# Reworked edge-index prefetch and segment-cut loading in the three-pass graph kernel

A Trainium2 kernel in raw Bass, reviewed for correctness before it was run.

## The reference

~~~python
import numpy as np
import jax
import jax.numpy as jnp
def _softmax(x, axis=-1):
    return jax.nn.softmax(x, axis=axis)
def _gelu(x):
    return jax.nn.gelu(x, approximate=True)
def _silu(x):
    return jax.nn.silu(x)
def _sigmoid(x):
    return jax.nn.sigmoid(x)
def _layernorm(x, axis=-1, eps=1e-05):
    m = jnp.mean(x, axis=axis, keepdims=True)
    v = jnp.var(x, axis=axis, keepdims=True)
    return (x - m) / jnp.sqrt(v + eps)
def _scatter_add(tgt, idx, src, axis=0):
    return tgt.at[idx].add(src)
def _segment_sum(src, seg, n):
    return jax.ops.segment_sum(src, seg, n)
kernel_name = 'mk_gnn_resnorm_d2_gnn_r8_599f3b'
def setup_inputs(seed: int=0):
    np.random.seed(seed)
    _w = jnp.asarray
    def _rec_inputs():
        import jax
        import jax.numpy as jnp
        _gk = jax.random.key(seed)
        x = -0.0005121 + 1.001 * jax.random.normal(jax.random.fold_in(_gk, 1), (12500, 64), jnp.float32)
        src = jax.random.randint(jax.random.fold_in(_gk, 2), (200000,), 0, 12500, jnp.int32)
        dst = jax.random.randint(jax.random.fold_in(_gk, 3), (200000,), 0, 12500, jnp.int32)
        _o = jnp.argsort(dst, stable=True)
        src = src[_o]
        dst = dst[_o]
        return (x, src, dst)
    x, src, dst = _rec_inputs()
    def _L0_gnn_setup():
        import jax, jax.numpy as jnp
        import numpy as np
        N, E, D, H = (6250, 100000, 64, 4)
        NEG_SLOPE = 0.2
        EPS = 1e-16
        def _gat(x, src, dst, W, att_src, att_dst, bias, n):
            xw = (x @ W).reshape(n, H, D)
            a_src = jnp.einsum('nhc,hc->nh', xw, att_src)
            a_dst = jnp.einsum('nhc,hc->nh', xw, att_dst)
            logits = jax.nn.leaky_relu(a_src[src] + a_dst[dst], NEG_SLOPE)
            m = jax.ops.segment_max(logits, dst, num_segments=n)
            ex = jnp.exp(logits - m[dst])
            s = jax.ops.segment_sum(ex, dst, num_segments=n)
            alpha = ex / (s[dst] + EPS)
            msg = xw[src] * alpha[..., None]
            out = jax.ops.segment_sum(msg, dst, num_segments=n)
            return out.mean(axis=1) + bias
        key = jax.random.key(seed)
        ks = jax.random.split(key, 16)
        sc = 1.0 / np.sqrt(D)
        inp = {'x': jax.random.normal(ks[0], (N, D), jnp.float32), 'edge_index': jax.random.randint(ks[1], (2, E), 0, N, jnp.int64)}
        for i, tag in ((2, '1'), (9, '2')):
            inp['W' + tag] = jax.random.normal(ks[i], (D, H * D), jnp.float32) * sc
            inp['att_src' + tag] = jax.random.normal(ks[i + 1], (H, D), jnp.float32) * sc
            inp['att_dst' + tag] = jax.random.normal(ks[i + 2], (H, D), jnp.float32) * sc
            inp['b' + tag] = jnp.zeros((D,), jnp.float32)
            inp['lW' + tag] = jax.random.normal(ks[i + 3], (D, D), jnp.float32) * sc
            inp['lb' + tag] = jnp.zeros((D,), jnp.float32)
        return inp
    _L0_gnn_all = _L0_gnn_setup()
    _L0_gnn_in = {k: v for k, v in _L0_gnn_all.items() if k in ('W1', 'att_src1', 'att_dst1', 'b1', 'lW1', 'lb1', 'W2', 'att_src2', 'att_dst2', 'b2', 'lW2', 'lb2')}
    del _L0_gnn_all
    def _L1_gnn_setup():
        import jax, jax.numpy as jnp
        import numpy as np
        N_NODES = 6250
        N_EDGES = 100000
        IN_C = 64
        key = jax.random.key(seed)
        ks = jax.random.split(key, 7)
        c2 = 2 * IN_C
        return {'features': jax.random.normal(ks[0], (N_NODES, IN_C), dtype=jnp.float32), 'W_lin': jax.random.normal(ks[1], (c2, c2), dtype=jnp.float32) / np.sqrt(c2), 'b_lin': jax.random.normal(ks[2], (c2,), dtype=jnp.float32) * 0.01, 'W_out': jax.random.normal(ks[3], (IN_C, c2), dtype=jnp.float32) / np.sqrt(c2), 'b_out': jax.random.normal(ks[4], (IN_C,), dtype=jnp.float32) * 0.01, 'src': jax.random.randint(ks[5], (N_EDGES,), 0, N_NODES, dtype=jnp.int32), 'dst': jax.random.randint(ks[6], (N_EDGES,), 0, N_NODES, dtype=jnp.int32)}
    _L1_gnn_all = _L1_gnn_setup()
    _L1_gnn_in = {k: v for k, v in _L1_gnn_all.items() if k in ('W_lin', 'b_lin', 'W_out', 'b_out')}
    del _L1_gnn_all
    return {'x': x, 'src': src, 'dst': dst, 'L0_gnn_W1': _L0_gnn_in['W1'], 'L0_gnn_att_src1': _L0_gnn_in['att_src1'], 'L0_gnn_att_dst1': _L0_gnn_in['att_dst1'], 'L0_gnn_b1': _L0_gnn_in['b1'], 'L0_gnn_lW1': _L0_gnn_in['lW1'], 'L0_gnn_lb1': _L0_gnn_in['lb1'], 'L0_gnn_W2': _L0_gnn_in['W2'], 'L0_gnn_att_src2': _L0_gnn_in['att_src2'], 'L0_gnn_att_dst2': _L0_gnn_in['att_dst2'], 'L0_gnn_b2': _L0_gnn_in['b2'], 'L0_gnn_lW2': _L0_gnn_in['lW2'], 'L0_gnn_lb2': _L0_gnn_in['lb2'], 'L1_gnn_W_lin': _L1_gnn_in['W_lin'], 'L1_gnn_b_lin': _L1_gnn_in['b_lin'], 'L1_gnn_W_out': _L1_gnn_in['W_out'], 'L1_gnn_b_out': _L1_gnn_in['b_out']}
def reference(x, src, dst, L0_gnn_W1, L0_gnn_att_src1, L0_gnn_att_dst1, L0_gnn_b1, L0_gnn_lW1, L0_gnn_lb1, L0_gnn_W2, L0_gnn_att_src2, L0_gnn_att_dst2, L0_gnn_b2, L0_gnn_lW2, L0_gnn_lb2, L1_gnn_W_lin, L1_gnn_b_lin, L1_gnn_W_out, L1_gnn_b_out):
    import jax
    import jax.numpy as jnp
    def _L0_gnn_ref(x, edge_index, W1, att_src1, att_dst1, b1, lW1, lb1, W2, att_src2, att_dst2, b2, lW2, lb2):
        import jax, jax.numpy as jnp
        import numpy as np
        N, E, D, H = (6250, 100000, 64, 4)
        NEG_SLOPE = 0.2
        EPS = 1e-16
        def _gat(x, src, dst, W, att_src, att_dst, bias, n):
            xw = (x @ W).reshape(n, H, D)
            a_src = jnp.einsum('nhc,hc->nh', xw, att_src)
            a_dst = jnp.einsum('nhc,hc->nh', xw, att_dst)
            logits = jax.nn.leaky_relu(a_src[src] + a_dst[dst], NEG_SLOPE)
            m = jax.ops.segment_max(logits, dst, num_segments=n)
            ex = jnp.exp(logits - m[dst])
            s = jax.ops.segment_sum(ex, dst, num_segments=n)
            alpha = ex / (s[dst] + EPS)
            msg = xw[src] * alpha[..., None]
            out = jax.ops.segment_sum(msg, dst, num_segments=n)
            return out.mean(axis=1) + bias
        src, dst = (edge_index[0], edge_index[1])
        n = x.shape[0]
        h = _gat(x, src, dst, W1, att_src1, att_dst1, b1, n) + (x @ lW1 + lb1)
        h = jax.nn.relu(h)
        out = _gat(h, src, dst, W2, att_src2, att_dst2, b2, n) + (h @ lW2 + lb2)
        return out
    def _L1_gnn_ref(features, W_lin, b_lin, W_out, b_out, src, dst):
        import jax, jax.numpy as jnp
        import numpy as np
        N_NODES = 6250
        N_EDGES = 100000
        IN_C = 64
        n_nodes = features.shape[0]
        ef = jnp.concatenate([features[src], features[dst]], axis=-1)
        att = jax.nn.relu(ef @ W_lin.T + b_lin)
        mx = jax.ops.segment_max(att, dst, num_segments=n_nodes)
        ex = jnp.exp(att - mx[dst])
        den = jax.ops.segment_sum(ex, dst, num_segments=n_nodes)
        alpha = ex / den[dst]
        new_features = jax.ops.segment_sum(alpha * ef, dst, num_segments=n_nodes)
        return new_features @ W_out.T + b_out
    edge_index = jnp.stack([src, dst])
    x = _layernorm(x + _L0_gnn_ref(x, edge_index, L0_gnn_W1, L0_gnn_att_src1, L0_gnn_att_dst1, L0_gnn_b1, L0_gnn_lW1, L0_gnn_lb1, L0_gnn_W2, L0_gnn_att_src2, L0_gnn_att_dst2, L0_gnn_b2, L0_gnn_lW2, L0_gnn_lb2), axis=-1)
    x = _layernorm(x + _L1_gnn_ref(x, L1_gnn_W_lin, L1_gnn_b_lin, L1_gnn_W_out, L1_gnn_b_out, src, dst), axis=-1)
    return x
_drawn_inputs = setup_inputs
def setup_inputs(seed=0):
    import zlib
    import numpy as np
    out = dict(_drawn_inputs(seed))
    spreads = {'L0_gnn_b1': (0.0, 0.1),
     'L0_gnn_lb1': (0.0, 0.1),
     'L0_gnn_b2': (0.0, 0.1),
     'L0_gnn_lb2': (0.0, 0.1)}
    factors = {'L0_gnn_att_dst1': 2.94,
     'L0_gnn_att_dst2': 18.5,
     'L1_gnn_b_lin': 64.0,
     'L1_gnn_b_out': 7.598}
    for name, (base, spread) in spreads.items():
        noise = np.random.default_rng([zlib.crc32(name.encode()), seed]).standard_normal(out[name].shape)
        drawn = base * np.exp(spread * noise) if base else spread * noise
        out[name] = jnp.asarray(drawn.astype(out[name].dtype))
    for name, factor in factors.items():
        out[name] = (out[name] * factor).astype(out[name].dtype)
    return out
~~~

## The kernel before

This version passed the check below.

Parts that the change does not touch are left out, as marked.

~~~python
import math
from contextlib import ExitStack
from dataclasses import dataclass
import concourse.bass as bass
from concourse import mybir
F32 = mybir.dt.float32
I32 = mybir.dt.int32
BF16 = mybir.dt.bfloat16
ALU = mybir.AluOpType
ACT = mybir.ActivationFunctionType
AX = mybir.AxisListType
P = 128
RING = 6
@dataclass(frozen=True)
class Unit:
    q: object
    s: int
    @property
    def u(self):
        return RING * self.q + self.s
    @property
    def k(self):
        return self.s % 2
    @property
    def half(self):
        return RING // 2 * self.q + self.s // 2
    def plus(self, d):
        return Unit(self.q + (self.s + d) // RING, (self.s + d) % RING)
    def below(self, u):
        return isinstance(self.q, int) and self.u < u
    def at_least(self, u):
        return isinstance(self.q, int) and self.u >= u
def unit(u):
    return Unit(u // RING, u % RING)
def build(nc, x, src, dst, W1, att_src1, att_dst1, b1, lW1, lb1, W2, att_src2, att_dst2, b2, lW2, lb2,
          W_lin, b_lin, W_out, b_out, out):
    N, D = x.shape
    E = src.shape[0]
    H = att_src1.shape[0]
    assert D == 64 and H == 4
    G = 12
    UE = G * P
    NU = -(-E // UE)
    FULL = E // UE
    LAST = E - FULL * UE
    LASTC = -(-LAST // P)
    W, HALO = 112, 48
    LO = [0, 3, 10, 16, 23, 30, 37, 44, 52, 59, 66, 74]
    HI = [13, 22, 32, 41, 50, 59, 68, 77, 85, 94, 103, 112]
    SUBS = [h - l for l, h in zip(LO, HI)]
    SUB = max(SUBS)
    THIRD = G // 3
    WIDE = [max(SUBS[THIRD * t:THIRD * t + THIRD]) for t in range(3)]
    assert NU == 131 and FULL == 130 and LASTC == 3 and HI[-1] == W
    SPAN = P + 2 * HALO
    EP = NU * UE
    NB = -(-N // P)
    NX = NB * P
    NT = N + P
    XP, XB = 112, 112
    XREST = N - XP * (XB - 1)
    assert 64 <= XREST < XP and NT >= N + W
    GW, OW = D + 1 + H, H + D
    HALF = 72
    QUAD = 32
    RUNS = P // QUAD
    RUN = UE // RUNS
    LONG = RUN + 2 * HALO
    assert RUN == QUAD * G and LONG % HALO == 0 and HALO <= 2 * QUAD <= QUAD * LASTC
    NEG = -1e30
    OUTSIDE, BEFORE = 20000, -5
    ALPHA_EPS, LN_EPS, SLOPE, DEN_MIN = 1e-16, 1e-5, 0.2, 1e-30
    XPART = 24
    XPARTS = [(e0, min(e0 + XPART, XB - 1)) for e0 in range(0, XB - 1, XPART)]
    XLOADED, XSTORED = [16, 16, 16, 48], [32, 32, 32, 96]
    XGROUPS = [(b, min(b + 6, XB)) for b in range(0, XB, 6)]
    NXG = len(XGROUPS)
    assert XPART % 6 == 0
    RAW = 3
    SPREADS = [0, RING, 36, 68, 100, NU]
    def landed(p, c, each, tail, each3=None, tail3=None):
        before = p * (each * len(range(c.s, NU, RING)) - (each - tail if (NU - 1) % RING == c.s else 0))
        if p == 2 and each3 is not None:
# ... lines 84 to 94 left out
    with ctx:
        mem, x_prep, first, prep, late, banks = [ExitStack() for _ in range(6)]
        def sb(name, shape, dt=F32):
            return mem.enter_context(nc.sbuf_tensor(name, shape, dt))
        def sb_prep(name, shape, dt=F32):
            return prep.enter_context(nc.sbuf_tensor(name, shape, dt))
        def sb_x(name, shape, dt=F32):
            return x_prep.enter_context(nc.sbuf_tensor(name, shape, dt))
        def sb_over_x(name, shape, dt=F32):
            return first.enter_context(nc.sbuf_tensor(name, shape, dt))
        def sb_late(name, shape, dt=F32):
            return late.enter_context(nc.sbuf_tensor(name, shape, dt))
        def ps(name, shape):
            return banks.enter_context(nc.psum_tensor(name, shape, F32))
        def sem(name):
            return ctx.enter_context(nc.semaphore(name))
        flag = ctx.enter_context(nc.sbuf_tensor("flag", [1, 1], I32))
        def scratch(name, shape, dt=F32):
            return nc.dram_tensor(name, shape, dt).ap()
# ... lines 114 to 179 left out
        x_prep.close()
        away = sb_over_x("away", [W, UE])
        hot_t = [sb_over_x(f"hot_t{k}", [W, UE]) for k in range(2)]
        share = sb_over_x("share", [P, G, H, SUB])
        most = sb_over_x("most", [P, 2 * LONG])
        over = sb_over_x("over", [P, G, D])
        logit3 = sb_over_x("logit3", [P, G, D])
        near = sb_over_x("near", [P, G, D])
        prob3 = [sb_over_x(f"prob3{k}", [P, G, 2 * D]) for k in range(2)]
        cut3 = [sb_over_x(f"cut3{k}", [P, 2 * LONG + 1], BF16) for k in range(2)]
        row_out = [sb_over_x(f"row_out{k}", [W, D]) for k in range(2)]
        sb_over_x("rest_of_x", [P, 1040])
        rows = sb_over_x("rows", [P, RING * G * 2 * D])
        src_i = sb_prep("src_i", [P, UE], I32)
        src_f = sb_prep("src_f", [P, UE])
        srct_i = sb_prep("srct_i", [LASTC, UE], I32)
        srct_f = sb_prep("srct_f", [LASTC, UE])
        DW = P + UE + 50
        dst_i = sb_prep("dst_i", [P, DW], I32)
# ... lines 199 to 235 left out
        SMAX = H + H * (D + 1)
# ... lines 237 to 440 left out
        TAIL = NU - 4
# ... lines 442 to 452 left out
        NCH = -(-E // P)
        GB = NX // P
        CH = (H, H, D)
        SW = (H * (D + 1), H * (D + 1), 2 * D)
# ... lines 457 to 519 left out
        def general_vector(dve):
# ... lines 521 to 527 left out
            def chunk(p, c):
# ... lines 529 to 566 left out
                dve.wait_ge(g_reduced, done + ch // H)
                nc.vector.tensor_tensor(g_sum[:, 0:ch], g_most[:, 0:ch], g_held[:, 0:ch], ALU.max).then_inc(g_most_ready, 1)
                dve.wait_ge(g_most_ready, n + 1)
                nc.vector.tensor_tensor(g_power[:, 0, 0:ch], g_held[:, 0:ch], g_sum[:, 0:ch], ALU.subtract)\
# ... lines 571 to 593 left out
            def block_row(p, b):
# ... lines 595 to 601 left out
                else:
                    nc.vector.tensor_scalar(g_den[:, :], g_sum[:, 2 * D:3 * D], DEN_MIN, None, ALU.max).then_inc(g_den_ready, 2)
                w = H if p < 2 else D
                dve.wait_ge(g_den_ready, 2 * n + 2)
# ... lines 606 to 614 left out
                if p == 0:
                    nc.vector.tensor_tensor(g_pre[:, :], bank_s[:, 0:D], g_own[:, H:OW], ALU.add).then_inc(g_pre_ready, 1)
                    dve.wait_ge(g_pre_ready, n + 1)
                    nc.vector.tensor_scalar(g_row[:, 0:D], g_pre[:, :], 0.0, None, ALU.max).then_inc(g_row_made, 1)
                    dve.wait_ge(g_extra, n + 1)
                    nc.vector.tensor_copy(g_row[:, D + 1:GW], bank_c[:, 0:H]).then_inc(g_row_part, 1)
# ... lines 621 to 680 left out
        def general_tensor(pe):
            pe.wait_ge(g_cleared, 16 * 3 * GB)
            for p in range(3):
                ch, sw = CH[p], SW[p]
                with pe.Fori(0, NCH) as c:
# ... lines 686 to 691 left out
                    for k in range(ch // H):
                        if k:
                            pe.wait_ge(g_reduced, done + k)
                        for h in range(H):
                            i = H * k + h
# ... lines 697 to 722 left out
                        nc.tensor.matmul(bank_c[:, 0:w], turned[:, :], w_row[:, :], start=True, stop=True).then_inc(g_extra, 1)
                    else:
                        nc.tensor.matmul(bank_s[:, 0:D], turned[:, :], w_last[:, :], start=True, stop=True)\
                            .then_inc(g_mixed, 1)
        general = (general_sync, general_gpsimd, general_vector, general_scalar, general_tensor)
        block = ctx.enter_context(nc.Block())
        def loads(p, c):
            return 16 * c.half + 16 * (p * len(range(c.k, NU, 2)) + 1)
        def cuts_loaded(p, c):
            each = 16 * (RUNS if p == 2 else 2)
            return each * c.half + each + 32 * p * len(range(c.k, NU, 2))
        @block.sync
        def _(sp):
            sp.dma_start(src_i[:, :], src[0:P * UE].rearrange("(p e) -> p e", p=P)).then_inc(src_in, 16)
            sp.wait_ge(cleared, 1)
            sp.dma_start(srct_i[0:2, :], src[P * UE:FULL * UE].rearrange("(p e) -> p e", p=2)).then_inc(src_in, 16)
            sp.dma_start(srct_i[2:3, 0:LAST], src[FULL * UE:E].rearrange("(p e) -> p e", p=1)).then_inc(src_in, 16)
            sp.dma_start(dst_i[0:1, P:DW], dst[0:DW - P].rearrange("(p e) -> p e", p=1)).then_inc(dst_in, 16)
            for q0, q1 in ((1, 113), (113, P)):
                sp.dma_start(dst_i[q0:q1, :], bass.AP(dst.tensor, q0 * UE - P, [[UE, q1 - q0], [1, DW]])).then_inc(dst_in, 16)
            sp.wait_ge(cleared, 2)
            sp.dma_start(dstt_i[0:2, :], bass.AP(dst.tensor, P * UE - P, [[UE, 2], [1, DW]])).then_inc(dst_in, 16)
            sp.dma_start(dstt_i[2:3, 0:P + LAST], dst[FULL * UE - P:E].rearrange("(p e) -> p e", p=1)).then_inc(dst_in, 16)
            sp.dma_start(dstl_i[:, :], dst[FULL * UE:E].rearrange("(p e) -> p e", p=1)).then_inc(dst_in, 16)
            x_rows = x[0:XP * (XB - 1), :].rearrange("(p b) c -> p (b c)", p=XP)
            for k, (e0, e1) in enumerate(XPARTS):
                sp.dma_start(x_in_sb[:, e0 * D:e1 * D], x_rows[:, e0 * D:e1 * D]).then_inc(x_moved[min(k, len(XLOADED) - 1)], 16)
            sp.wait_ge(cleared, 4)
            sp.dma_start(x_in_sb[0:XREST, (XB - 1) * D:XB * D], x[XP * (XB - 1):N, :]).then_inc(x_moved[-1], 16)
            sp.dma_start(base_i[0:1, 0:NU], bass.AP(dst.tensor, 0, [[0, 1], [UE, NU]])).then_inc(base_in, 16)
            sp.dma_start(end_i[:, :], bass.AP(dst.tensor, (FULL - 1) * UE, [[0, P], [UE, 2]])).then_inc(base_in, 16)
            sp.wait_ge(cleared, 5)
            sp.dma_start(cut_row[0:HALO].rearrange("(p e) -> p e", p=1), pad_b[0:1, 0:HALO]).then_inc(cut_out, 16)
            sp.dma_start(cut_row[HALO + EP:HALO + EP + 64].rearrange("(p e) -> p e", p=1), pad_b[0:1, 0:64])\
                .then_inc(cut_out, 16)
            sp.wait_ge(prep_step, 9)
            for t in range(3):
                sp.dma_start(tab[t][N:NT, :], zeros[0:NT - N, 0:tab[t].shape[1]]).then_inc(table1_out, 16)
            sp.dma_start(w_in[1][:, :], W2).then_inc(weights_in, 16)
            for k, a in enumerate((att_src2, att_dst2)):
                sp.dma_start(att_in[1][k][:, :], a.rearrange("h c -> (h c)").partition_broadcast(D)).then_inc(weights_in, 16)
            sp.dma_start(w_next[0:D, 2 * H:2 * H + D], lW2).then_inc(weights_in, 16)
            sp.dma_start(w_next[D:D + 1, 2 * H:2 * H + D], lb2.rearrange("(a c) -> a c", a=1)).then_inc(weights_in, 16)
# ... lines 766 to 772 left out
            sp.wait_ge(rel_made, 2)
            sp.dma_start(rel_row[0:P * UE].rearrange("(p e) -> p e", p=P), rel_b[:, :]).then_inc(rel_out, 16)
            sp.dma_start(rel_row[P * UE:EP].rearrange("(p e) -> p e", p=LASTC), relt_b[:, :]).then_inc(rel_out, 16)
            sp.wait_ge(rel_made, 4)
            sp.dma_start(cut_row[HALO:HALO + P * UE].rearrange("(p e) -> p e", p=P), cut_b[:, :]).then_inc(cut_out, 16)
            sp.dma_start(cut_row[HALO + P * UE:HALO + EP].rearrange("(p e) -> p e", p=LASTC), cutt_b[:, :])\
                .then_inc(cut_out, 16)
# ... lines 780 to 784 left out
            spread_cuts(0)
            sp.wait_ge(rel_out, 32)
            sp.wait_ge(base_in, 36)
            tab_rows = tab[0][0:XP * (XB - 1), :].rearrange("(p b) c -> p b c", p=XP)
            for k, (e0, e1) in enumerate(XPARTS):
                done = len([g for g in XGROUPS if g[0] < e1])
                sp.wait_ge(coef_kept, 2 * done)
                sp.wait_ge(x_kept, done)
                half = k % 2 * XPART
                sp.dma_start(tab_rows[:, e0:e1, :], x_tab[:, half:half + e1 - e0, :]).then_inc(x_moved[min(k, len(XLOADED) - 1)], 16)
            sp.dma_start(tab[0][XP * (XB - 1):N, :], x_tab[0:XREST, half + XB - 1 - e0, :]).then_inc(x_moved[min(k, len(XLOADED) - 1)], 16)
            def copy_dst():
                sp.wait_ge(cleared, 7)
                sp.dma_start(dst_pad[P:P + E].rearrange("(q e) -> q e", e=1250), dst.rearrange("(q e) -> q e", e=1250))\
                    .then_inc(dst_copied, 16)
                sp.dma_start(dst_pad[P + E:P + EP + 64].rearrange("(p e) -> p e", p=P), pad_i[:, 0:10])\
                    .then_inc(dst_copied, 16)
                sp.dma_start(dst_pad[0:P].rearrange("(p e) -> p e", p=P), pad_i[:, 10:11]).then_inc(dst_copied, 16)
            def fetch_edges(p, c):
                k = c.k
                e = P * chunks(c)
                sp.dma_start(rel_t[k][:, 0:e], (rel_row if p < 2 else rel_runs)[bass.ds(UE * c.u, e)].partition_broadcast(W))\
                    .then_inc(rel_in[k], 16)
            def fetch_cuts(p, c):
                k = c.k
                run_len, span = run_of(c)
                if p < 2:
                    r = chunks(c) * H
                    sp.dma_start(cut[k][0:r, :], cut_rep.rearrange("c h e -> (c h) e")[bass.ds(G * H * c.u, r), :])\
                        .then_inc(cut_in[k], 32)
                else:
                    for i in range(RUNS):
                        run = cut_row[bass.ds(UE * c.u + run_len * i, 1)]
                        sp.dma_start(cut3[k][QUAD * i:QUAD * i + QUAD, 0:2 * span].rearrange("p (j e) -> p j e", j=2),
                                     bass.AP(cut_row.tensor, run.offset, [[0, QUAD], [0, 2], [1, span]]))\
                            .then_inc(cut_in[k], 16)
            def fetch_own(p, c):
                at = base_of(c)
                if p < 2:
                    sp.dma_start(own[c.s][:, :], tab[p][bass.ds(at, W), :]).then_inc(own_in[c.s], 32)
                else:
                    sp.dma_start(own3[c.s][:, :], tab[2][bass.ds(at, W), 0:2 * D]).then_inc(own_in[c.s], 32)
            def base_of(c):
                return sp.value_load(base_i[0:1, bass.ds(c.u, 1)], min_val=0, max_val=N - 1)
            def store(p, c):
                n, k = NU * p + c.u, c.k
                if p == 2 and c.at_least(FULL - 1):
                    return
                sp.wait_ge(row_kept_v, n + 1)
                if p < 2:
                    sp.wait_ge(row_kept_a, n + 1)
                sp.sem_inc(go, 1)
                if not (p == 0 and c.below(1)):
                    sp.wait_ge(row_stored, 32 * n)
                    sp.sem_inc(go, 1)
                if p < 2:
                    at = base_of(c)
                    sp.dma_start(tab[p + 1][bass.ds(at, W), :], (row if p == 0 else row3)[k][:, :]).then_inc(row_stored, 32)
                else:
                    low_at = sp.value_load(low_i[0:1, bass.ds(c.u, 1)], min_val=0, max_val=N - W)
                    sp.dma_start(out[bass.ds(low_at, W), :], row_out[k][:, :]).then_inc(row_stored, 32)
            for p in range(3):
                if p == 2:
                    sp.wait_ge(rel_spread, 16 * NU)
                for u in range(2):
                    fetch_edges(p, unit(u))
                    if p == 0 and u == 0:
                        sp.wait_ge(cut_spread, 16)
                    fetch_cuts(p, unit(u))
                if p == 0:
                    sp.wait_ge(table1_out, 48)
                    for k in range(len(XLOADED)):
                        sp.wait_ge(x_moved[k], XSTORED[k])
                        sp.sem_inc(go, 1)
                for u in range(RING):
                    fetch_own(p, unit(u))
                for u in range(2, 4):
                    sp.wait_ge(hot_t_ready, NU * p + u - 1)
                    sp.sem_inc(go, 1)
                    fetch_edges(p, unit(u))
                sp.wait_ge(most_ready, NU * p + 1)
                sp.sem_inc(go, 1)
                fetch_cuts(p, unit(2))
                for c in units(sp):
                    n = NU * p + c.u
                    if p == 1:
                        run = rel_row[bass.ds(UE * c.u, 1)].offset
                        sp.dma_start(bass.AP(rel_runs.tensor, run, [[P, chunks(c)], [QUAD, RUNS], [1, QUAD]]),
                                     bass.AP(rel_row.tensor, run, [[QUAD, chunks(c)], [run_of(c)[0], RUNS], [1, QUAD]]))\
                            .then_inc(rel_spread, 16)
                    if not c.at_least(NU - 4):
                        sp.wait_ge(hot_t_ready, n + 3)
                        sp.sem_inc(go, 1)
                        fetch_edges(p, c.plus(4))
                    if not c.at_least(NU - 3):
                        sp.wait_ge(most_ready, n + 2)
                        sp.sem_inc(go, 1)
                        if p == 0 and c.below(4) and c.at_least(3):
                            sp.wait_ge(cut_spread, 16 * (len(SPREADS) - 1))
                        fetch_cuts(p, c.plus(3))
                    if p == 0 and c.below(3):
                        for i in range(2 * c.u + 1, min(2 * c.u + 3, len(SPREADS) - 1)):
                            spread_cuts(i)
# ... lines 888 to 953 left out
        def _(dve):
# ... lines 955 to 959 left out
            nc.vector.memset(x_in_sb[64:XP, (XB - 1) * D:XB * D], 0.0).then_inc(cleared, 1)
            nc.vector.memset(pad_b[:, :], NEG).then_inc(cleared, 1)
            nc.vector.memset(pad_i[:, 0:10], OUTSIDE).then_inc(cleared, 1)
            nc.vector.memset(pad_i[:, 10:11], BEFORE).then_inc(cleared, 1)
# ... lines 964 to 1020 left out
            dve.wait_ge(prep_step, 63)
            nc.vector.tensor_scalar(cut_b[:, :], step_f[:, :], NEG, None, ALU.mult).then_inc(rel_made, 1)
            nc.vector.tensor_scalar(cutt_b[:, :], stept_f[:, :], NEG, None, ALU.mult).then_inc(rel_made, 1)
            dve.wait_ge(base_in, 32)
            nc.vector.memset(base_i[0:1, 0:1], 0).then_inc(base_in, 1)
            nc.vector.memset(base_i[0:1, NU:NU + 1], N).then_inc(base_in, 1)
            dve.wait_ge(base_in, 34)
            nc.vector.tensor_copy(base_row[:, :], base_i[:, :]).then_inc(base_in, 1)
            dve.wait_ge(base_in, 35)
            nc.vector.tensor_scalar(low_i[:, :], base_row[:, :], float(N - W), None, ALU.min).then_inc(base_in, 1)
            nc.vector.tensor_copy(end_f[:, :], end_i[:, :]).then_inc(prep_step, 1)
            dve.wait_ge(prep_step, 64)
# ... lines 1033 to 1086 left out
            for n_p, rel, at, col in ((P, rel_f, dst_f, 0), (2, relt_f, dstt_f, 3)):
# ... lines 1088 to 1091 left out
                nc.vector.tensor_tensor(apart[0:n_p, :], at[0:n_p, P + HALO:P + HALO + UE], at[0:n_p, P:P + UE],
                                        ALU.subtract).then_inc(test_step, 1)
                dve.wait_ge(test_step, done + 3)
                nc.vector.tensor_scalar(chunk_lo[0:n_p, :], chunk_lo[0:n_p, :], 0.0, None, ALU.is_lt, ALU.add,
                                        accum_out=outside[0:n_p, col:col + 1]).then_inc(test_step, 1)
                nc.vector.tensor_scalar(chunk_hi[0:n_p, :], chunk_hi[0:n_p, :], -0.5, None, ALU.is_gt, ALU.add,
                                        accum_out=outside[0:n_p, col + 1:col + 2]).then_inc(test_step, 1)
                nc.vector.tensor_scalar(apart[0:n_p, :], apart[0:n_p, :], 0.5, None, ALU.is_lt, ALU.add,
                                        accum_out=outside[0:n_p, col + 2:col + 3]).then_inc(test_step, 1)
                dve.wait_ge(test_step, done + 6)
                done += 6
            first_l = dstl_f[0:1, 0:1]
# ... lines 1104 to 1146 left out
            def runs_of_edges():
                for i in range(RUNS):
                    for k in range(RUNS):
                        to, at = slice(QUAD * i, QUAD * i + QUAD), slice(QUAD * k, QUAD * k + QUAD)
                        cs, js = slice(k, G, RUNS), slice(G // RUNS * i, G // RUNS * i + G // RUNS)
                        nc.vector.tensor_copy(idx_run[to, 0:FULL, cs], idx_all[at, 0:FULL, js]).then_inc(runs_made, 1)
                        nc.vector.tensor_tensor(rel_run[to, 0:FULL, cs], rel_all[at, 0:FULL, js],
                                                lo_c[at, js].unsqueeze(1).to_broadcast([QUAD, FULL, G // RUNS]), ALU.add)\
                            .then_inc(runs_made, 1)
                nc.vector.memset(prev_run[0:P - QUAD, :, :], 0.0).then_inc(runs_made, 1)
                for k in range(2):
                    nc.vector.memset(cut3[k][:, 2 * LONG:2 * LONG + 1], NEG).then_inc(runs_made, 1)
                for k in range(2):
                    at = P - 2 * QUAD + QUAD * k
                    nc.vector.tensor_copy(prev_run[P - QUAD:P, k, :], prev_all[at:at + QUAD, :]).then_inc(runs_made, 1)
            def segment_most(p, n, c, rows_used, cuts, values, running, span, start):
                dve.wait_ge(cut_in[c.k], cuts_loaded(p, c))
                nc.vector.tensor_tensor_scan(running[:, 0:span], cuts[0:rows_used, 0:span], values, NEG,
                                             ALU.add, ALU.max).then_inc(upto_ready, 1)
                dve.wait_ge(upto_ready, n + 1)
                nc.vector.tensor_tensor_scan(most[0:rows_used, span - 1:start - 1:-1],
                                             cuts[0:rows_used, span:start:-1],
                                             running[:, span - 1:start - 1:-1], NEG,
                                             ALU.add, ALU.max).then_inc(most_ready, 1)
            def first_most(p, c):
                dve.wait_ge(front_ready, NU * p + c.u + 1)
                r = chunks(c) * H
                segment_most(p, NU * p + c.u, c, r, cut[c.k], front[0:r, :], upto[0:r, :], SPAN, HALO)
            def logits(n, c):
                m = chunks(c)
                w = 2 * m * H
                dve.wait_ge(added_ready, n + 1)
                nc.vector.tensor_reduce(a_dst[:, 0:m * H], own_at[:, 0:m, :, :].rearrange("p j i h -> p j h i"), AX.X, ALU.add)\
                    .then_inc(leaky_step, 1)
                dve.wait_ge(leaky_step, 4 * n + 1)
                nc.vector.tensor_tensor(added[:, 0:m, :, :], added[:, 0:m, :, :],
                                        a_dst[:, 0:m * H].rearrange("p (j h) -> p j h", h=H).unsqueeze(2)
# ... lines 1184 to 1186 left out
                dve.wait_ge(leaky_step, 4 * n + 3)
                nc.vector.tensor_tensor(leaky[:, 0:w], fifth[:, 0:w], added_flat[:, 0:w], ALU.max).then_inc(leaky_step, 1)
                dve.wait_ge(leaky_step, 4 * n + 4)
                both = leaky[:, 0:w].rearrange("p (j k h) -> p j k h", k=2, h=H)
                nc.vector.tensor_tensor(logit[:, 0:w // 2].rearrange("p (j h) -> p j h", h=H), both[:, :, 0, :], both[:, :, 1, :],
                                        ALU.subtract).then_inc(logit_ready, 1)
            def split_own(p, c, step):
                n, k = NU * p + c.u, c.k
                at, left = own[c.s][:, 0:H], parts_left[:, :]
                if step == 0:
                    dve.wait_ge(own_in[c.s], landed(p, c, 2, 2))
                    nc.vector.tensor_copy(parts[k][:, 0:H], at).then_inc(own_split, 1)
                    return
                dve.wait_ge(own_split, 4 * n + step)
                if step == 1:
                    nc.vector.tensor_tensor(left, at, parts[k][:, 0:H], ALU.subtract).then_inc(own_split, 1)
                elif step == 2:
                    nc.vector.tensor_copy(parts[k][:, H:2 * H], left).then_inc(own_split, 1)
                else:
                    nc.vector.tensor_tensor(parts[k][:, 2 * H:3 * H], left, parts[k][:, H:2 * H], ALU.subtract)\
                        .then_inc(own_split, 1)
            def shares(n, c):
                to, to_prev = share_of(c)
                if not (isinstance(n, int) and n == 0):
                    dve.wait_ge(sums_ready, n - 1 if c.at_least(NU - 1) else n)
                if not c.below(1):
                    nc.vector.tensor_scalar(to_prev[:, :], prob[1 - c.k][:, G - 1, :], prev_all[:, bass.ds(c.u, 1)],
# ... lines 1214 to 1346 left out
            def edge_means(m):
                dve.wait_ge(sums_ready, 2 * NU + m + 1)
                nc.vector.tensor_scalar(low[:, :], summed3[D:2 * D, :], DEN_MIN, None, ALU.max).then_inc(low_step, 1)
                dve.wait_ge(low_step, 2 * m + 1)
                nc.vector.reciprocal(low[:, :], low[:, :]).then_inc(low_step, 1)
# ... lines 1352 to 1380 left out
            def last_most(c):
                at, m = G * c.s, chunks(c)
                run_len, span = run_of(c)
                turned_e = ps_t[:, 0:2 * span]
                dve.wait_ge(beside_kept, c.u + 1)
                nc.vector.transpose(turned_e.rearrange("p (j e) -> p j e", j=2)[:, :, HALO:HALO + run_len]
                                    .rearrange("p j (c b) -> p c j b", b=QUAD),
                                    rows_e[:, at:at + m, D:2 * D].rearrange("p c (j a) -> p c j a", a=QUAD))\
                    .then_inc(body_turned, 1)
                dve.wait_ge(body_turned, c.u + 1)
                segment_most(2, 2 * NU + c.u, c, P, cut3[c.k], turned_e, turned_e, 2 * span, HALO)
                dve.wait_ge(most_ready, 2 * NU + c.u + 1)
                both = most[:, 0:2 * span].rearrange("p (j e) -> p j e", j=2)
                nc.vector.transpose(back[:, 0:m, :].rearrange("p c (j a) -> p c j a", a=QUAD),
                                    both[:, :, HALO:HALO + run_len].rearrange("p j (c b) -> p c j b", b=QUAD))\
                    .then_inc(back_ready, 1)
            def with_own(c):
                at, m = G * c.s, chunks(c)
                dve.wait_ge(own3_ready, c.u + 1)
                if not c.below(2):
# ... lines 1401 to 1415 left out
            for c in units(dve):
# ... lines 1417 to 1419 left out
                nc.vector.scalar_tensor_tensor(out=logit3[:, 0:m, :], in0=near[:, 0:m, :], scalar=0.0, in1=middle[:, 0:m, :],
                                               op0=ALU.max, op1=ALU.subtract).then_inc(logit_ready, 1)
                if not c.at_least(NU - 1):
                    turn_stops(c.plus(1))
# ... lines 1424 to 1450 left out
        def _(act):
            for i in range(2):
                act.dma_start(w_in[0][D * i:D * i + D, :], W1).then_inc(weights1_in, 16)
            for k, a in enumerate((att_src1, att_dst1)):
                act.dma_start(att_in[0][k][:, :], a.rearrange("h c -> (h c)").partition_broadcast(2 * D))\
                    .then_inc(weights1_in, 16)
            act.dma_start(x_bias[:, H:OW], b1.partition_broadcast(XP)).then_inc(weights1_in, 16)
            act.dma_start(x_bias2[:, :], lb1.partition_broadcast(XP)).then_inc(weights1_in, 16)
            act.wait_ge(prep_step, 2)
            for i in range(2):
# ... lines 1461 to 1494 left out
            def one_hots_turned(p, c):
                n, k = NU * p + c.u, c.k
                act.wait_ge(rel_in[k], loads(p, c))
                if not (p == 0 and c.below(1)):
                    act.wait_ge(hot_t_ready, n)
                e = P * chunks(c)
                nc.scalar.activation(away[:, 0:e], rel_t[k][:, 0:e], ACT.Abs, bias=minus_row[0:W, 0:1]).then_inc(away_ready, 1)
                act.wait_ge(away_ready, n + 1)
                nc.scalar.activation((hot_b if p < 2 else hot_t)[k][:, 0:e], away[:, 0:e], ACT.Relu, bias=ones[0:W, 0:1], scale=-1.0)\
                    .then_inc(hot_t_ready, 1)
            def strip_of(p, c):
                n, at = NU * p + c.u, G * c.s
                a_src = rows_g[:, :, D + 1:GW]
                act.wait_ge(rows_in[c.s], rest_landed(p, c))
                act.wait_ge(first_in[c.s], first_landed(p, c))
                if not (p == 0 and c.below(1)):
                    act.wait_ge(strip_used, n)
                if not c.below(1):
                    before = G * c.plus(-1).s + G - 1
                    nc.scalar.activation(strip[:, 0, :], a_src[:, before, :], ACT.Copy).then_inc(strip_ready, 1)
# ... lines 1515 to 1542 left out
            def last_runs(c):
                for i in range(RUNS):
                    j, k = (LASTC * i + c) // RUNS, (LASTC * i + c) % RUNS
                    to, at = slice(QUAD * i, QUAD * i + QUAD), slice(QUAD * k, QUAD * k + QUAD)
                    nc.scalar.activation(idx_run[to, FULL, c:c + 1], idx_all[at, FULL, j:j + 1], ACT.Copy).then_inc(runs_made, 1)
                    nc.scalar.activation(rel_run[to, FULL, c:c + 1], rel_all[at, FULL, j:j + 1], ACT.Identity,
                                         bias=lo_c[at, j:j + 1]).then_inc(runs_made, 1)
            def raise_logits(p, c):
                act.wait_ge(logit_ready, NU * p + c.u + 1)
# ... lines 1552 to 1571 left out
                for r in range(3 * u, 3 * u + 3):
                    act.wait_ge(x_turned, NXG + r + 1)
                    if r >= 2:
                        act.wait_ge(coef_made, NXG + r - 1)
                    nc.scalar.activation(raw_t[r % 2], bank_t[0:D, 512 * (r % 2):512 * (r % 2) + 4 * P], ACT.Copy)\
                        .then_inc(x_copied, 1)
                act.wait_ge(coef_made, NXG + 3 * u + 3)
                nc.scalar.activation(rows_g[:, G * u:G * u + G, D + 1:GW],
                                     raw_bank[u][:, 0:G * H].rearrange("p (j h) -> p j h", h=H), ACT.Copy).then_inc(x_kept, 1)
            for p in range(2):
                for u in range(0 if p else RAW, RING):
                    stage_indices(p, unit(u))
                if p == 0:
                    for u in range(RAW):
                        raw_coefs(u)
                one_hots_turned(p, unit(0))
                one_hots_turned(p, unit(1))
                strip_of(p, unit(0))
                raise_logits(p, unit(0))
# ... lines 1591 to 1653 left out
                        of = c if alone else c.plus(1)
                    last = nc.scalar.activation(both[here, :, HALO + run_len:span], outer[of.s % 3][other, :, 0:HALO],
                                                ACT.Copy, scale=scale)
                last.then_inc(beside_kept, 1)
            def relu_over(c):
                act.wait_ge(added_ready, 2 * NU + c.u + 1)
                m = chunks(c)
                nc.scalar.activation(middle[:, 0:m, :], over[:, 0:m, :], ACT.Relu).then_inc(over_ready, 1)
            p = 2
            act.wait_ge(runs_made, 2 * RUNS * (RUNS + LASTC) + 5)
            for u in range(RING):
                stage_indices(p, unit(u))
            one_hots_turned(p, unit(0))
            one_hots_turned(p, unit(1))
            keep_beside(unit(0))
            relu_over(unit(0))
            for c in units(act):
                n, k = NU * p + c.u, c.k
                act.wait_ge(logit_ready, n + 1)
# ... lines 1673 to 1694 left out
        def _(pe):
# ... lines 1696 to 1775 left out
            def own_part(p, c):
                n, k = NU * p + c.u, c.k
                pe.wait_ge(own_split, 4 * n + 4)
                pe.wait_ge(hot_t_ready, n + 1)
                if not (p == 0 and c.below(1)):
                    pe.wait_ge(logit_ready, n)
# ... lines 1782 to 1784 left out
            def fronts(p, c):
# ... lines 1786 to 1790 left out
                for i in range(3):
                    done = nc.tensor.transpose(fronts_of_three[0:m * H, P * i:P * i + P], cells[:, H * i:H * i + m * H],
                                               ident[:, :])
                done.then_inc(front_ready, 1)
                nc.tensor.matmul(added[:, 0:m, 0, :], ident[:, :], strip[:, 1:m + 1, :], start=False, stop=False,
                                 skip_group_check=True).then_inc(strip_used, 1)
            def mosts(n, c):
                m = chunks(c)
                pe.wait_ge(most_ready, n + 1)
                nc.tensor.matmul(added[:, 0:m, 1, :], most[0:m * H, HALO:HALO + P], ident[0:m * H, 0:m * H],
                                 start=False, stop=True, skip_group_check=True).then_inc(added_ready, 1)
            def sums_of(n, c):
# ... lines 1803 to 1812 left out
                for j in range(chunks(c)):
# ... lines 1814 to 1817 left out
                    opened = True
                done.then_inc(sums_ready, 1)
            def heads(p, n, c):
                pe.wait_ge(sums_kept, n + 1)
# ... lines 1822 to 1824 left out
                for h in range(H):
                    done = nc.tensor.matmul(mixed[:, h, :], sums_kept_in(c)[:, h, :], w_heads[p][:, h, :], start=True, stop=True)
                done.then_inc(mixed_ready, 1)
            def turn_row(p, c):
                pe.wait_ge(row_made, NU * p + c.u + 1)
# ... lines 1830 to 1934 left out
_INS = ['x', 'src', 'dst', 'L0_gnn_W1', 'L0_gnn_att_src1', 'L0_gnn_att_dst1', 'L0_gnn_b1', 'L0_gnn_lW1', 'L0_gnn_lb1',
        'L0_gnn_W2', 'L0_gnn_att_src2', 'L0_gnn_att_dst2', 'L0_gnn_b2', 'L0_gnn_lW2', 'L0_gnn_lb2',
        'L1_gnn_W_lin', 'L1_gnn_b_lin', 'L1_gnn_W_out', 'L1_gnn_b_out']
def kernel(**inputs):
# ... lines 1939 to 1943 left out
    for name in _INS:
        a = np.ascontiguousarray(inputs[name])
        arrays[f"in_{name}"] = a
        args.append(nc.dram_tensor(f"in_{name}", a.shape, mybir.dt.from_np(a.dtype), kind="ExternalInput").ap())
    shape = inputs['x'].shape
    args.append(nc.dram_tensor("out_0", shape, F32, kind="ExternalOutput").ap())
# ... lines 1950 to 1953 left out
~~~

## The change

The change takes work off the SP queue. In the edge pass, one DMA now loads a single copy of each unit's cut row for all 128 partitions, replacing four DMAs that each loaded two copies. The segment-max scan runs once per feature half over the same cuts, so `cut3` is half as wide. Edge-offset prefetches for unit u+2 are issued from ACT right after the activations that free the buffer, which removes SP's waits on `hot_t_ready`. The bounds arguments on `value_load` are dropped.

~~~diff
--- before.py
+++ after.py
@@ -185,9 +185,9 @@
         over = sb_over_x("over", [P, G, D])
         logit3 = sb_over_x("logit3", [P, G, D])
         near = sb_over_x("near", [P, G, D])
         prob3 = [sb_over_x(f"prob3{k}", [P, G, 2 * D]) for k in range(2)]
-        cut3 = [sb_over_x(f"cut3{k}", [P, 2 * LONG + 1], BF16) for k in range(2)]
+        cut3 = [sb_over_x(f"cut3{k}", [P, LONG + 1], BF16) for k in range(2)]
         row_out = [sb_over_x(f"row_out{k}", [W, D]) for k in range(2)]
         sb_over_x("rest_of_x", [P, 1040])
         rows = sb_over_x("rows", [P, RING * G * 2 * D])
         src_i = sb_prep("src_i", [P, UE], I32)
@@ -728,10 +728,13 @@
         block = ctx.enter_context(nc.Block())
         def loads(p, c):
             return 16 * c.half + 16 * (p * len(range(c.k, NU, 2)) + 1)
         def cuts_loaded(p, c):
-            each = 16 * (RUNS if p == 2 else 2)
-            return each * c.half + each + 32 * p * len(range(c.k, NU, 2))
+            return 32 * c.half + 32 + 32 * p * len(range(c.k, NU, 2))
+        def fetch_edges(eng, p, c):
+            e = P * chunks(c)
+            eng.dma_start(rel_t[c.k][:, 0:e], (rel_row if p < 2 else rel_runs)[bass.ds(UE * c.u, e)].partition_broadcast(W))\
+                .then_inc(rel_in[c.k], 16)
         @block.sync
         def _(sp):
             sp.dma_start(src_i[:, :], src[0:P * UE].rearrange("(p e) -> p e", p=P)).then_inc(src_in, 16)
             sp.wait_ge(cleared, 1)
@@ -799,34 +802,28 @@
                     .then_inc(dst_copied, 16)
                 sp.dma_start(dst_pad[P + E:P + EP + 64].rearrange("(p e) -> p e", p=P), pad_i[:, 0:10])\
                     .then_inc(dst_copied, 16)
                 sp.dma_start(dst_pad[0:P].rearrange("(p e) -> p e", p=P), pad_i[:, 10:11]).then_inc(dst_copied, 16)
-            def fetch_edges(p, c):
-                k = c.k
-                e = P * chunks(c)
-                sp.dma_start(rel_t[k][:, 0:e], (rel_row if p < 2 else rel_runs)[bass.ds(UE * c.u, e)].partition_broadcast(W))\
-                    .then_inc(rel_in[k], 16)
             def fetch_cuts(p, c):
                 k = c.k
                 run_len, span = run_of(c)
                 if p < 2:
                     r = chunks(c) * H
                     sp.dma_start(cut[k][0:r, :], cut_rep.rearrange("c h e -> (c h) e")[bass.ds(G * H * c.u, r), :])\
                         .then_inc(cut_in[k], 32)
                 else:
-                    for i in range(RUNS):
-                        run = cut_row[bass.ds(UE * c.u + run_len * i, 1)]
-                        sp.dma_start(cut3[k][QUAD * i:QUAD * i + QUAD, 0:2 * span].rearrange("p (j e) -> p j e", j=2),
-                                     bass.AP(cut_row.tensor, run.offset, [[0, QUAD], [0, 2], [1, span]]))\
-                            .then_inc(cut_in[k], 16)
+                    run = cut_row[bass.ds(UE * c.u, 1)]
+                    sp.dma_start(cut3[k][:, 0:span + 1],
+                                 bass.AP(cut_row.tensor, run.offset, [[run_len, RUNS], [0, QUAD], [1, span + 1]]))\
+                        .then_inc(cut_in[k], 32)
             def fetch_own(p, c):
                 at = base_of(c)
                 if p < 2:
                     sp.dma_start(own[c.s][:, :], tab[p][bass.ds(at, W), :]).then_inc(own_in[c.s], 32)
                 else:
                     sp.dma_start(own3[c.s][:, :], tab[2][bass.ds(at, W), 0:2 * D]).then_inc(own_in[c.s], 32)
             def base_of(c):
-                return sp.value_load(base_i[0:1, bass.ds(c.u, 1)], min_val=0, max_val=N - 1)
+                return sp.value_load(base_i[0:1, bass.ds(c.u, 1)])
             def store(p, c):
                 n, k = NU * p + c.u, c.k
                 if p == 2 and c.at_least(FULL - 1):
                     return
@@ -840,15 +837,15 @@
                 if p < 2:
                     at = base_of(c)
                     sp.dma_start(tab[p + 1][bass.ds(at, W), :], (row if p == 0 else row3)[k][:, :]).then_inc(row_stored, 32)
                 else:
-                    low_at = sp.value_load(low_i[0:1, bass.ds(c.u, 1)], min_val=0, max_val=N - W)
+                    low_at = sp.value_load(low_i[0:1, bass.ds(c.u, 1)])
                     sp.dma_start(out[bass.ds(low_at, W), :], row_out[k][:, :]).then_inc(row_stored, 32)
             for p in range(3):
                 if p == 2:
                     sp.wait_ge(rel_spread, 16 * NU)
                 for u in range(2):
-                    fetch_edges(p, unit(u))
+                    fetch_edges(sp, p, unit(u))
                     if p == 0 and u == 0:
                         sp.wait_ge(cut_spread, 16)
                     fetch_cuts(p, unit(u))
                 if p == 0:
@@ -857,12 +854,8 @@
                         sp.wait_ge(x_moved[k], XSTORED[k])
                         sp.sem_inc(go, 1)
                 for u in range(RING):
                     fetch_own(p, unit(u))
-                for u in range(2, 4):
-                    sp.wait_ge(hot_t_ready, NU * p + u - 1)
-                    sp.sem_inc(go, 1)
-                    fetch_edges(p, unit(u))
                 sp.wait_ge(most_ready, NU * p + 1)
                 sp.sem_inc(go, 1)
                 fetch_cuts(p, unit(2))
                 for c in units(sp):
@@ -871,12 +864,8 @@
                         run = rel_row[bass.ds(UE * c.u, 1)].offset
                         sp.dma_start(bass.AP(rel_runs.tensor, run, [[P, chunks(c)], [QUAD, RUNS], [1, QUAD]]),
                                      bass.AP(rel_row.tensor, run, [[QUAD, chunks(c)], [run_of(c)[0], RUNS], [1, QUAD]]))\
                             .then_inc(rel_spread, 16)
-                    if not c.at_least(NU - 4):
-                        sp.wait_ge(hot_t_ready, n + 3)
-                        sp.sem_inc(go, 1)
-                        fetch_edges(p, c.plus(4))
                     if not c.at_least(NU - 3):
                         sp.wait_ge(most_ready, n + 2)
                         sp.sem_inc(go, 1)
                         if p == 0 and c.below(4) and c.at_least(3):
@@ -1154,25 +1143,25 @@
                                                 lo_c[at, js].unsqueeze(1).to_broadcast([QUAD, FULL, G // RUNS]), ALU.add)\
                             .then_inc(runs_made, 1)
                 nc.vector.memset(prev_run[0:P - QUAD, :, :], 0.0).then_inc(runs_made, 1)
                 for k in range(2):
-                    nc.vector.memset(cut3[k][:, 2 * LONG:2 * LONG + 1], NEG).then_inc(runs_made, 1)
-                for k in range(2):
                     at = P - 2 * QUAD + QUAD * k
                     nc.vector.tensor_copy(prev_run[P - QUAD:P, k, :], prev_all[at:at + QUAD, :]).then_inc(runs_made, 1)
-            def segment_most(p, n, c, rows_used, cuts, values, running, span, start):
+            def segment_most(p, n, c, parts):
                 dve.wait_ge(cut_in[c.k], cuts_loaded(p, c))
-                nc.vector.tensor_tensor_scan(running[:, 0:span], cuts[0:rows_used, 0:span], values, NEG,
-                                             ALU.add, ALU.max).then_inc(upto_ready, 1)
+                for cuts, values, running, _ in parts:
+                    done = nc.vector.tensor_tensor_scan(running, cuts[:, 0:-1], values, NEG, ALU.add, ALU.max)
+                done.then_inc(upto_ready, 1)
                 dve.wait_ge(upto_ready, n + 1)
-                nc.vector.tensor_tensor_scan(most[0:rows_used, span - 1:start - 1:-1],
-                                             cuts[0:rows_used, span:start:-1],
-                                             running[:, span - 1:start - 1:-1], NEG,
-                                             ALU.add, ALU.max).then_inc(most_ready, 1)
+                for cuts, _, running, to in parts:
+                    span = running.shape[1]
+                    done = nc.vector.tensor_tensor_scan(to[:, span - 1:HALO - 1:-1], cuts[:, span:HALO:-1],
+                                                        running[:, span - 1:HALO - 1:-1], NEG, ALU.add, ALU.max)
+                done.then_inc(most_ready, 1)
             def first_most(p, c):
                 dve.wait_ge(front_ready, NU * p + c.u + 1)
                 r = chunks(c) * H
-                segment_most(p, NU * p + c.u, c, r, cut[c.k], front[0:r, :], upto[0:r, :], SPAN, HALO)
+                segment_most(p, NU * p + c.u, c, [(cut[c.k][0:r, :], front[0:r, :], upto[0:r, :], most[0:r, 0:SPAN])])
             def logits(n, c):
                 m = chunks(c)
                 w = 2 * m * H
                 dve.wait_ge(added_ready, n + 1)
@@ -1387,9 +1376,11 @@
                                     .rearrange("p j (c b) -> p c j b", b=QUAD),
                                     rows_e[:, at:at + m, D:2 * D].rearrange("p c (j a) -> p c j a", a=QUAD))\
                     .then_inc(body_turned, 1)
                 dve.wait_ge(body_turned, c.u + 1)
-                segment_most(2, 2 * NU + c.u, c, P, cut3[c.k], turned_e, turned_e, 2 * span, HALO)
+                halves_of = [slice(span * j, span * j + span) for j in range(2)]
+                segment_most(2, 2 * NU + c.u, c, [(cut3[c.k][:, 0:span + 1], turned_e[:, h], turned_e[:, h], most[:, h])
+                                                  for h in halves_of])
                 dve.wait_ge(most_ready, 2 * NU + c.u + 1)
                 both = most[:, 0:2 * span].rearrange("p (j e) -> p j e", j=2)
                 nc.vector.transpose(back[:, 0:m, :].rearrange("p c (j a) -> p c j a", a=QUAD),
                                     both[:, :, HALO:HALO + run_len].rearrange("p j (c b) -> p c j b", b=QUAD))\
@@ -1501,8 +1492,10 @@
                 nc.scalar.activation(away[:, 0:e], rel_t[k][:, 0:e], ACT.Abs, bias=minus_row[0:W, 0:1]).then_inc(away_ready, 1)
                 act.wait_ge(away_ready, n + 1)
                 nc.scalar.activation((hot_b if p < 2 else hot_t)[k][:, 0:e], away[:, 0:e], ACT.Relu, bias=ones[0:W, 0:1], scale=-1.0)\
                     .then_inc(hot_t_ready, 1)
+                if not c.at_least(NU - 2):
+                    fetch_edges(act, p, c.plus(2))
             def strip_of(p, c):
                 n, at = NU * p + c.u, G * c.s
                 a_src = rows_g[:, :, D + 1:GW]
                 act.wait_ge(rows_in[c.s], rest_landed(p, c))
@@ -1577,8 +1570,9 @@
                         .then_inc(x_copied, 1)
                 act.wait_ge(coef_made, NXG + 3 * u + 3)
                 nc.scalar.activation(rows_g[:, G * u:G * u + G, D + 1:GW],
                                      raw_bank[u][:, 0:G * H].rearrange("p (j h) -> p j h", h=H), ACT.Copy).then_inc(x_kept, 1)
+            act.wait_ge(rel_out, 32)
             for p in range(2):
                 for u in range(0 if p else RAW, RING):
                     stage_indices(p, unit(u))
                 if p == 0:
@@ -1659,9 +1653,10 @@
                 act.wait_ge(added_ready, 2 * NU + c.u + 1)
                 m = chunks(c)
                 nc.scalar.activation(middle[:, 0:m, :], over[:, 0:m, :], ACT.Relu).then_inc(over_ready, 1)
             p = 2
-            act.wait_ge(runs_made, 2 * RUNS * (RUNS + LASTC) + 5)
+            act.wait_ge(runs_made, 2 * RUNS * (RUNS + LASTC) + 3)
+            act.wait_ge(rel_spread, 16 * NU)
             for u in range(RING):
                 stage_indices(p, unit(u))
             one_hots_turned(p, unit(0))
             one_hots_turned(p, unit(1))
~~~

## The check

The check is the build for the chip, then a run in the instruction-level simulator with its race detector on. The run must end, and the outputs must be finite and agree with the reference within bounds. The ways it can end:

A. it passes
B. a data race: two accesses to the same memory (SBUF, PSUM or DRAM) that nothing orders, a PSUM bank conflict among them
C. a semaphore race: a wait that different increments can meet, or an increment or clear that is not ordered with a wait and can change what the wait sees
D. deadlock or hang: instructions wait on each other for ever, whether the build finds the cycle, the simulator stops, or the run times out
E. NaN or inf turns up in an output or on the way
F. wrong values: finite, but they differ from the reference by more than the check allows
G. a read of memory that was never written or still holds another tile's data, or an access out of bounds
H. the build refuses the kernel: no space, an operand or instruction that the hardware rules do not allow, or a check of the builder such as low-precision accumulation
I. the chip stops the program with an error

## The review, before the run

**SBUF layout (least trusted).** `cut3` lies in the `sb_over_x` stack, which reuses the space freed by `x_prep.close()`. Below it come `row_out`, the filler `sb_over_x("rest_of_x", [P, 1040])` and then `rows`. The filler's name and place say that `rows` must start past the end of the x-preparation buffers. The first RAW=3 units fill `rows` while x is still being prepared.

Floats per partition in front of `rows`, without `cut3`:
- `away` 1536, `hot_t` 3072, `share` 12·4·38 = 1824, `most` 960
- `over`, `logit3` and `near` 2304, `prob3` 3072, `row_out` 128, filler 1040
- total 13936

The old `cut3` pair added 961, or 976 if padded to 32 bytes. The new pair adds 481 or 496. So `rows` moves down by 480 floats, from about 14900 to about 14420, and the filler is unchanged.

On the other side, `x_in_sb` takes XB·D = 7168. `x_tab` holds 48 blocks of a table row. If that row is OW+GW = 137 wide, it takes 6576, which makes 13744 together. Two turned-x buffers of three 112-column pairs add at least 672, giving 14416. `x_bias` (68) and `x_bias2` (64), or 512-wide turned buffers, push the sum past 14432 while still fitting the old limit. The declarations are not shown. Unless x preparation holds almost nothing else, its last buffers now share bytes with unit 0 of `rows`. Gathers into `rows` and x-preparation accesses have no wait between them, because they were disjoint before.

**ACT prefetch.** `fetch_edges(act, p, c.plus(2))` overwrites `rel_t[c.k]`, which the Abs activation reads. The ordering is `act.wait_ge(away_ready, n + 1)`, placed before Relu. It holds if the wait blocks ACT's sequencer. Whether it would still hold if the wait rode only on the Relu engine instruction is not settled here. This is a second, smaller race risk.

**`rel_in` counts.** SP loads units 0 and 1, and ACT loads 2 to 130 because the guard is `NU - 2`. That is one load of 16 per unit, and each parity has at most one in flight. The next pass's SP loads follow the final stores as before. Sources are covered by `act.wait_ge(rel_out, 32)` and `act.wait_ge(rel_spread, 16 * NU)`.

**`cut_in` counts.** Every pass now adds 32 per load, which matches `32 * c.half + 32 + 32 * p * len(...)`. Reuse is still gated by `most_ready` n+2.

**Cut addressing.** Partition 32i+q reads from offset UE·u + run_len·i, which is right for both halves. The largest index is 199680+288+192 = 200160, inside `cut_row`. Column `span` is loaded, so the backward scan reads no stale cell.

**DMA shapes.** The destination is [128, span+1] and the source is [4, 32, span+1]. Every other visible DMA matches shapes, so a builder check could refuse this one. `cuts[:, 0:-1]` also needs `cut` to be exactly SPAN+1 wide. Unbounded `value_load` results in `bass.ds(at, W)` are a similar small build risk.

**Scans.** The two forward scans write disjoint halves of `turned_e`. `upto_ready` and `most_ready` are raised on the last scan of each group, and DVE is FIFO. `most` is written over [HALO, span) in each half, which covers the transpose's reads. Separate NEG starts are numerically safe.

**`runs_made`.** 32 + 24 + 1 + 2 = 59 = 2·4·7 + 3, so the new wait is exact.

**Deadlock.** The new ACT wait on `rel_out` depends on earlier SP and DVE preparation, and no cycle is visible.

The synchronisation arithmetic closes. The unchanged filler does not, and its failure would be an unordered overlap between x preparation and `rows`.

A 0.34, B 0.43, C 0.03, D 0.03, E 0.02, F 0.03, G 0.03, H 0.08, I 0.01

Forecast: B

## The result

The version failed with a data race.

~~~text
RaceCondition: Single-core race (core 0)
WRITE(x_t0) without proper synchronization with prior op WRITE(rows) which is Pool instruction #11, but this WRITE is only synchronized with Pool instructions through #10.
Prior Instruction I-2364 :  PL Memset out=[dt.float32@rows_set+64:[[9216, 128], [72, 36]]] mode=Const constant=1065353216  update:S[consts_ready]++1
Current Instruction I-10184 : ACT Activation wait:S[x_turned]>=1 out=[dt.float32@x_t0_set:[[336, 128], [1, 336]]] in=[dt.float32@psum_set:[[4096, 128], [1, 336]], 0, 1, 0] func=ActivationFunctionType.Copy  update:S[x_copied]++1
~~~

## The repair

A later version passed the same check. Against the failing version:

~~~diff
--- before.py
+++ after.py
@@ -182,19 +182,19 @@
         hot_t = [sb_over_x(f"hot_t{k}", [W, UE]) for k in range(2)]
         share = sb_over_x("share", [P, G, H, SUB])
         most = sb_over_x("most", [P, 2 * LONG])
         over = sb_over_x("over", [P, G, D])
         logit3 = sb_over_x("logit3", [P, G, D])
         near = sb_over_x("near", [P, G, D])
         prob3 = [sb_over_x(f"prob3{k}", [P, G, 2 * D]) for k in range(2)]
         cut3 = [sb_over_x(f"cut3{k}", [P, LONG + 1], BF16) for k in range(2)]
         row_out = [sb_over_x(f"row_out{k}", [W, D]) for k in range(2)]
-        sb_over_x("rest_of_x", [P, 1040])
+        sb_over_x("rest_of_x", [P, 1520])
         rows = sb_over_x("rows", [P, RING * G * 2 * D])
         src_i = sb_prep("src_i", [P, UE], I32)
         src_f = sb_prep("src_f", [P, UE])
         srct_i = sb_prep("srct_i", [LASTC, UE], I32)
         srct_f = sb_prep("srct_f", [LASTC, UE])
         DW = P + UE + 50
         dst_i = sb_prep("dst_i", [P, DW], I32)
         dst_f = sb_prep("dst_f", [P, DW])
         dstt_i = sb_prep("dstt_i", [LASTC, DW], I32)
~~~

## Why

The cause is one changed line and one line left alone. `cut3` became `[P, LONG + 1]` instead of `[P, 2 * LONG + 1]`, while the filler stayed `sb_over_x("rest_of_x", [P, 1040])`. Both are declared before `rows`, in the stack that takes over the space freed by `x_prep.close()`. The filler's width therefore helps decide where `rows` starts.

`LONG` is RUN + 2·HALO = 384 + 96 = 480. Each `cut3` tile went from 961 to 481 BF16 elements. Over the two tiles that is 4·480 = 1920 bytes, or 480 floats per partition, and padding each tile to 32 bytes gives the same figure. `rows` moved down 480 floats, into bytes that x preparation still uses.

The message names the first pair found. I-2364 is a Pool memset of 1.0 (`constant=1065353216`) at `rows_set+64`, stride 72, count 36. That is column D = 64 of the 72-wide rows (`HALF`), and 36 equals RAW·G = 3·12.

I-10184 is an ACT copy of 336 floats into `x_t0`. The wait printed on it is on `x_turned`, and by the message its ordering covers Pool only "through #10", while the memset is Pool #11. No wait joins them because the two tensors were meant to be disjoint. If x preparation ended at or below the old start of `rows`, the intruded region lies within the first 480 floats. The memset elements in those 480 are at 64, 136, 208, 280, 352 and 424: at most six, all in unit 0.

The repair changes one line: `sb_over_x("rest_of_x", [P, 1520])`. Since 1520 = 1040 + 480, it puts `rows` back exactly where it was in the version that passed. This is a cure: the two tensors no longer share bytes, so no ordering between them is needed. It gives back the space that narrowing `cut3` had saved.

The rest of the change is unrelated. These all stand unchanged in the version that passed:
- the `fetch_edges` calls from ACT
- the single cut DMA with its four-by-32 source
- the per-half scans
- the `cut_in`, `runs_made`, `rel_out` and `rel_spread` waits
- the `value_load` calls without bounds

Three things are not settled. The address of `x_t0` is not printed, so the exact number of shared floats is unknown. Whether other x-preparation buffers also overlapped `rows` is unknown, because the check stopped at the first pair. The lines that declare the x-preparation buffers and issue the memset are left out.

## On a chip

It would very likely do harm on a chip: the skill page "Trainium Architecture — The Big Picture" says engines run in parallel and that unsynchronised access to the same memory is a real hazard. By the code and the message, either order can lose data: the copy into `x_t0` overwrites ones in column 64 of `rows`, or the memset overwrites part of `x_t0`, which matters if that part is still to be read. How far this would move the outputs is not run.

## The review in hindsight

The review was right in letter and in cause. The step that decided it was "So `rows` moves down by 480 floats, from about 14900 to about 14420, and the filler is unchanged." The repair adds exactly those 480 floats back to the filler. Its guess of "two turned-x buffers of three 112-column pairs" also fits `x_t0`, which the message shows as 336 floats wide, and "unit 0 of `rows`" fits the region that can be shared.

Two details were looser. It named the gathers into `rows` as the conflicting access, whereas the pair reported is a Pool memset of ones against an ACT copy. Its first sum for x preparation, 14416, assumed a row width and fell just short of the new start of `rows`, so the overlap rested on buffers whose declarations are left out.

The doubts about the DMA shapes, the `cuts[:, 0:-1]` slice, the unbounded `value_load` and the ACT wait before the prefetch were all cleared, as far as this build and simulator check goes, by the later passing version, which keeps those lines.

## What to carry to other kernels

When a tile in a stacked SBUF region is resized, recompute the start of every tile declared after it and compare that with what is still live in the older use of the space. Treat a filler tile of fixed size as a layout constraint: to keep the next tile's start where it was, the filler changes by the same number of bytes in the other direction, or its size is derived from the tiles before it. Two tensors kept apart only by address have no wait between them, so shrinking an unrelated neighbour can create a race with no synchronisation line at fault.
